# A change to a kernel

A Trainium2 kernel in raw Bass. Each change is traced through the code before it is run; then its result is given, and at the end why.

## The inputs

From the reference program:

~~~python
kernel_name = 'mk_seq_preln_d1_jaxref_r8_30e4da'
_drawn_inputs = setup_inputs
def setup_inputs(seed: int=0):
    np.random.seed(seed)
    _w = jnp.asarray
    def _L0_attn_setup():
        import math
        import jax, jax.numpy as jnp
        import numpy as np
        N_EMBD = 128
        N_HEAD = 16
        HEAD_DIM = N_EMBD // N_HEAD
        key = jax.random.key(seed)
        k1, k2, k3, k4, k5 = jax.random.split(key, 5)
        B, T, C = (1, 512, N_EMBD)
        s = 1.0 / math.sqrt(C)
        return {'x': jax.random.normal(k1, (B, T, C), dtype=jnp.float32), 'w_qkv': jax.random.normal(k2, (C, 3 * C), dtype=jnp.float32) * s, 'b_qkv': jnp.zeros((3 * C,), dtype=jnp.float32), 'w_proj': jax.random.normal(k3, (C, C), dtype=jnp.float32) * s, 'b_proj': jnp.zeros((C,), dtype=jnp.float32)}
    _L0_attn_in = _L0_attn_setup()
    def _L0_ffn_setup():
        import jax, jax.numpy as jnp
        import numpy as np
        B, S, D, H, E = (4, 256, 128, 512, 8)
        THRESHOLD = 0.5
        key = jax.random.key(seed)
        ks = jax.random.split(key, 7)
        s_in = 1.0 / np.sqrt(D)
        s_h = 1.0 / np.sqrt(H)
        return {'x': jax.random.normal(ks[0], (B, S, D), dtype=jnp.float32), 'Wg': jax.random.uniform(ks[1], (D, E), jnp.float32, -s_in, s_in), 'bg': jax.random.uniform(ks[2], (E,), jnp.float32, -s_in, s_in), 'W1': jax.random.uniform(ks[3], (E, D, H), jnp.float32, -s_in, s_in), 'b1': jax.random.uniform(ks[4], (E, H), jnp.float32, -s_in, s_in), 'W2': jax.random.uniform(ks[5], (E, H, D), jnp.float32, -s_h, s_h), 'b2': jax.random.uniform(ks[6], (E, D), jnp.float32, -s_h, s_h)}
    _L0_ffn_in = _L0_ffn_setup()
    _d = {'L0_attn_x': _L0_attn_in['x'], 'L0_attn_w_qkv': _L0_attn_in['w_qkv'], 'L0_attn_b_qkv': _L0_attn_in['b_qkv'], 'L0_attn_w_proj': _L0_attn_in['w_proj'], 'L0_attn_b_proj': _L0_attn_in['b_proj'], 'L0_ffn_Wg': _L0_ffn_in['Wg'], 'L0_ffn_bg': _L0_ffn_in['bg'], 'L0_ffn_W1': _L0_ffn_in['W1'], 'L0_ffn_b1': _L0_ffn_in['b1'], 'L0_ffn_W2': _L0_ffn_in['W2'], 'L0_ffn_b2': _L0_ffn_in['b2']}
    _x0 = _d['L0_attn_x']
    _d['L0_attn_x'] = jax.random.normal(jax.random.fold_in(jax.random.key(seed), 1), (8, 512, 128), dtype=_x0.dtype)
    del _x0
    return _d
def setup_inputs(seed=0):
    import zlib
    import numpy as np
    out = dict(_drawn_inputs(seed))
    spreads = {'L0_attn_b_qkv': (0.0, 0.1), 'L0_attn_b_proj': (0.0, 0.1)}
    factors = {}
    for name, (base, spread) in spreads.items():
        noise = np.random.default_rng([zlib.crc32(name.encode()), seed]).standard_normal(out[name].shape)
        drawn = base * np.exp(spread * noise) if base else spread * noise
        out[name] = jnp.asarray(drawn.astype(out[name].dtype))
    for name, factor in factors.items():
        out[name] = (out[name] * factor).astype(out[name].dtype)
    return out
~~~

## The kernel

This version passes the check below. Parts that the changes do not touch are left out, as marked.

~~~python
from contextlib import ExitStack
import numpy as np
import concourse.bass as bass
from concourse import mybir
F32 = mybir.dt.float32
F32R = mybir.dt.float32r
BF16 = mybir.dt.bfloat16
ALU = mybir.AluOpType
ACT = mybir.ActivationFunctionType
AX = mybir.AxisListType
BATCH, T, C = 8, 512, 128
HEADS, HD = 16, 8
EXPERTS, HIDDEN = 8, 512
P = 128
TB = T // P
HC = HIDDEN // P
SLOTS = EXPERTS * HC
PAIRS = HEADS // 2
GROUPS, GH = 4, 4
EPS = 1e-5
SCALE = float(HD) ** -0.5
MASKED = -1e38
Q_PART = (0, 0, 1)
K_PART = (0, 1, 0)
M_ROW = 3
M_STEP = 16
B1_ROWS = 64 + EXPERTS
STACK_DMAS = 4
MAX_UNITS = ([(3, (j,)) for j in range(GH)] + [(20, (j,)) for j in range(GH)]
             + [(1, (0, 2)), (1, (1, 3))])
EXP_UNITS = ([((j, 0),) for j in range(GH)] + [((j, 1), (j, 3)) for j in range(GH)]
             + [((0, 2), (2, 2)), ((1, 2), (3, 2))])
N_U = len(MAX_UNITS)
CHUNK_END = (3, 7, 9)
UNITS_PER_SEQ = GROUPS * N_U
RING = 7
EARLY_RING = RING + 1
PT_SLOTS = 14
POOL_SPLITS = [s for s in range(SLOTS) if s % 2 == 1]
VECTOR_SPLITS = [s for s in range(SLOTS) if s not in POOL_SPLITS]
EXP_LAG = 12
HEAD_LAG, HEAD_UNITS = 16, 40
FFN_LAG = 55
PER_UNIT = SLOTS / UNITS_PER_SEQ
UNIT_COST = 230
ENTER = {"full": 190, "mask": 92, "scores": 190, "pv": 98}
SWITCH_DUE = 0.3
PV_DUE = 2
AFTER_PE, AFTER_OTHERS, AFTER_DMA = 175, 85, 2000
def visits():
    units = [(i, g, u) for i in range(BATCH) for g in range(GROUPS) for u in range(N_U)]
    result, done = [], 0
    for k in range(0, len(units) + EXP_LAG, 2):
        lag = HEAD_LAG if k <= HEAD_UNITS else EXP_LAG
        while done < k - lag:
            result.append(([], [("ex", *n) for n in units[done:done + 2]]))
            done += 2
        ex = units[done:done + 2] if done <= k - lag else []
        done += len(ex)
        result.append(([("max", *n) for n in units[k:k + 2]], [("ex", *n) for n in ex]))
    return result
def work_items():
    work, latest = {}, {}
    def put(engine, item, due, cost, *before):
        before = [b for b in before if b[1][1] is None or b[1][1] >= 0]
        if (engine, item[0]) in latest and item[0] not in ("max", "ex"):
            before.append(("turn", (engine, latest[(engine, item[0])])))
        latest[(engine, item[0])] = item
        work[(engine, item)] = (due, cost, before)
# ... lines 70 to 91 left out
    for i in range(BATCH):
# ... lines 93 to 115 left out
        for g in range(GROUPS):
# ... lines 117 to 136 left out
            put("sp", ("mrow", i, g), at, 1200, ("act", ("nm", i, g)))
            for c in range(3):
                at = t0 + 8 * g + PER_UNIT * (CHUNK_END[c] + EXP_LAG) + .5
                put("pool", ("causal", i, g, c), at, (650, 1300, 650)[c],
                    ("act", ("exp", i, g, CHUNK_END[c])), ("act", ("exp", i, g, CHUNK_END[c] - 1)))
            put("pe", ("pv", i, g), at + .5, 2290, *[("pool", ("causal", i, g, c)) for c in range(3)],
                ("pe", ("oT", *ago[2])), ("dve", ("v", i)))
            put("act", ("og", i, g), at + .6, 600, ("pe", ("pv", i, g)), ("pe", ("oT", *ago[2])))
            put("pe", ("oT", i, g), at + 1, 450, ("act", ("og", i, g)))
            put("dve", ("oT", i, g), at + 1.1, 550, ("pe", ("oT", i, g)), ("pe", ("OT", i - 1)))
        put("pe", ("OT", i), at + 1.5, 450, *[("dve", ("oT", i, g)) for g in range(GROUPS)])
        put("act", ("OT", i), at + 1.6, 600, ("pe", ("OT", i)), ("pe", ("proj", i - 1)))
        put("pe", ("proj", i), at + 1.7, 900, ("act", ("OT", i)))
        put("dve", ("proj", i), at + 1.8, 700, ("pe", ("proj", i)), ("pool", ("xbp", i)),
            ("dve", ("yT", i - 2)))
        put("dve", ("ln2a", i), at + 1.9, 1100, ("dve", ("proj", i)))
        put("dve", ("ln2b", i), at + 1.9, 600, ("dve", ("ln2a", i)))
# ... lines 154 to 198 left out
def emptied_by(item):
    kind = item[0]
    if kind == "max":
        return "dve", ("smax", *item[1:])
    if kind == "ex":
        return "act", ("exp", *item[1:])
    if kind in ("q", "k"):
        return "dve", (kind + "lo", item[1])
    if kind == "pv":
        return "act", ("og", *item[1:])
    if kind == "z":
        return ("act", ("hall", *item[1:])) if item[2] in POOL_SPLITS else ("dve", ("hlo", *item[1:]))
    return ("act" if kind in ("nm", "OT", "gate") else "dve"), item
def list_schedule():
    work = work_items()
    missing, opens = {}, {}
    for key, (_, _, before) in work.items():
        before = {b for b in before if b in work or b[0] == "turn"}
# ... lines 217 to 223 left out
    holder, turns, use = [None] * EARLY_RING, [0] * EARLY_RING, {}
    banks = EARLY_RING
    emptier = {}
    form = "full"
    score_visits = visits()
    def at(time, what, key):
        events.append((time, what, key))
        events.sort(key=lambda event: event[0])
    def fill(item):
        free = [n for n in range(banks) if holder[n] is None]
        bank = min(free, key=lambda n: turns[n])
        holder[bank] = item
        emptier[emptied_by(item)] = bank
        use[item] = (bank, turns[bank])
        turns[bank] += 1
    def start(now, engine, key):
        nonlocal form, banks
        cost = work[key][1]
        item = key[1]
        if item == ("x2T", 0):
            banks = RING
        if engine == "pe":
            new = "pv" if item[0] == "pv" else "full"
            if form != new:
                cost += ENTER[new]
            form = new
            if item[0] != "y":
                fill(item)
        order[engine].append(item)
        ready[engine].remove(key)
        idle[engine] = False
        at(now + cost, "idle", engine)
        at(now + cost, "turn", key)
        late = {"pe": AFTER_PE, "sp": AFTER_DMA}.get(engine, AFTER_OTHERS)
        at(now + cost + late, "done", key)
    def start_scores(now, mx, ex):
        nonlocal form
        cost = ENTER["scores"] if form != "scores" else 0
        form = "scores"
        for unit in (*mx, *ex):
            fill(unit)
            ready["pe"].remove(("pe", unit))
        cost += UNIT_COST * (2 if mx and ex and (mx[0][2] - ex[0][2]) % 2 == 0 else 1)
        for unit in ex:
            at(now + cost + AFTER_PE, "done", ("pe", unit))
        if mx:
            form = "full"
            cost += ENTER["mask"]
            for unit in mx:
                cost += UNIT_COST // (4 if unit[3] < GH else 2)
                at(now + cost + AFTER_PE, "done", ("pe", unit))
        order["pe"].append(("S", [m[1:] for m in mx], [x[1:] for x in ex]))
        idle["pe"] = False
        at(now + cost, "idle", "pe")
    def pick_pe(now):
        free = holder[:banks].count(None)
        best = pv = None
        for key in ready["pe"]:
            item = key[1]
            due = work[key][0]
            if item[0] in ("max", "ex"):
                continue
            if item[0] == "pv":
                if free and (pv is None or due < pv[0]):
                    pv = (due, key)
                continue
            if item[0] != "y" and not free:
                continue
            if item == ("x2T", 0) and None not in holder[:RING]:
                continue
            if item == ("z", 0, 0) and any(holder[RING:]):
                continue
            due += SWITCH_DUE if form != "full" else 0
            if best is None or due < best[0]:
                best = (due, key)
        if pv and (best is None or pv[0] + (PV_DUE if form == "full" else 0) < best[0]):
            best = pv
        if score_visits:
            mx, ex = score_visits[0]
            if free >= len(mx) + len(ex) and all(("pe", unit) in ready["pe"] for unit in (*mx, *ex)):
                due = min(work[("pe", unit)][0] for unit in (*mx, *ex))
                due += SWITCH_DUE if form == "full" else 0
                if best is None or due < best[0]:
                    if pv and form == "full" and free > len(mx) + len(ex):
                        start(now, "pe", pv[1])
                        return
                    start_scores(now, *score_visits.pop(0))
                    return
        if best is not None:
            start(now, "pe", best[1])
# ... lines 314 to 318 left out
        for engine in ready:
# ... lines 320 to 340 left out
ORDER, RING_USE, RING_TURNS, SPAN = list_schedule()
def block_program(nc, x, w_qkv, b_qkv, w_proj, b_proj, w_gate, b_gate, w1, b1, w2, b2, out):
    gates_dram = nc.dram_tensor("gates", [EXPERTS, T], F32).ap()
    with ExitStack() as ctx:
        def sb(name, shape, dt=F32):
            return ctx.enter_context(nc.sbuf_tensor(name, shape, dt))
        def bank(name):
            return ctx.enter_context(nc.psum_tensor(name, [P, T], F32))
        def sem(name):
            return ctx.enter_context(nc.semaphore(name))
# ... lines 351 to 354 left out
        mask16 = sb("mask16", [P, 2, P], BF16)
        mhalf = sb("mhalf", [P, TB])
        wqkv_in = sb("wqkv_in", [P, 3 * C])
        wqk_hi = sb("wqk_hi", [P, 2, C], F32R)
        wqk_lo = sb("wqk_lo", [P, 2, C], F32R)
        bqk = sb("bqk", [P, 2])
        bv = sb("bv", [P, C])
        wp = sb("wp", [P, C])
        bp = sb("bp", [P, C])
        wg_in = sb("wg_in", [P, EXPERTS])
        bg_in = sb("bg_in", [P, EXPERTS])
        wg_new = sb("wg_new", [P, EXPERTS])
        wg_hi = sb("wg_hi", [P, P], F32R)
# ... lines 368 to 385 left out
        v_sb = sb("v_sb", [P, TB, HEADS, 32])
        pm = sb("pm", [P, 2, 2, TB])
        negmax = sb("negmax", [P, GROUPS, TB, 2, 2])
        nm = sb("nm", [P, P], F32R)
        nmT = sb("nmT", [8 * TB, 2, P], F32R)
        pt = sb("pt", [P, PT_SLOTS, T])
        o_grp = sb("o_grp", [P, 2, T])
        rden = sb("rden", [P, TB, GH])
        o_tok = sb("o_tok", [P, TB, C])
        oT = sb("oT", [P, T])
        x1 = sb("x1", [P, 2, TB, C])
        x2n = xn
        x2T_hi = sb("x2T_hi", [P, 2, T], F32R)
        x2T_lo = sb("x2T_lo", [P, 2, T], F32R)
# ... lines 400 to 417 left out
        s_vset = sem("s_vset")
# ... lines 419 to 423 left out
        s_small = sem("s_small")
# ... lines 425 to 441 left out
        s_stack = [sem(f"s_stack{g}") for g in range(GROUPS)]
        s_merge = sem("s_merge")
        s_nmstep = sem("s_nmstep")
        s_nm = sem("s_nm")
        s_mrow = [sem(f"s_mrow{g}") for g in range(GROUPS)]
        s_causal = sem("s_causal")
        s_rden = sem("s_rden")
        s_x2n = sem("s_x2n")
        s_x2hi = sem("s_x2hi")
        s_prob = sem("s_prob")
        s_gw = sem("s_gw")
        s_gout = sem("s_gout")
        s_wb = [sem(f"s_wb{n}") for n in range(4)]
# ... lines 455 to 460 left out
        def wait(eng, s, n):
            if n > 0:
                eng.wait_ge(s, n)
        def full(*use):
            bank, turn = RING_USE[use]
            return s_full[bank], turn + 1
        def emptied(*use):
            bank, turn = RING_USE[use]
            return s_free[bank], turn + 1
        def bank_of(*use):
            return ring[RING_USE[use][0]]
        def free_sem(*use):
            return s_free[RING_USE[use][0]]
        def wait_split(eng, f, s):
            if s in VECTOR_SPLITS:
                eng.wait_ge(*emptied("z", f, s))
            else:
                eng.wait_ge(s_hlo_pool, f * len(POOL_SPLITS) + POOL_SPLITS.index(s) + 1)
        x_v = x.rearrange("b (t p) c -> b p t c", p=P)
        out_v = out.rearrange("b (t p) c -> b p t c", p=P)
        block = ctx.enter_context(nc.Block())
        @block.sync
        def _(sp):
            sp.dma_start(x_in[:, 0], x_v[0]).then_inc(s_x[0], 16)
            sp.dma_start(w1_in[:], w1.rearrange("e d h -> d e h")).then_inc(s_w1, 16)
            sp.wait_ge(s_b1zero, 1)
            for k in range(3):
                sp.dma_start(b1_in[32 * k:32 * k + EXPERTS, :], b1).then_inc(s_b1load, 16)
            sp.dma_start(x_in[:, 1], x_v[1]).then_inc(s_x[1], 16)
            sp.dma_start(bv[:], b_qkv[2 * C:].rearrange("(a c) -> a c", a=1)
                         .broadcast_to([P, C])).then_inc(s_small, 16)
            sp.dma_start(bp[:], b_proj.rearrange("(a c) -> a c", a=1)
                         .broadcast_to([P, C])).then_inc(s_small, 16)
            sp.dma_start(wp[:], w_proj).then_inc(s_small, 16)
            sp.dma_start(wg_in[:], w_gate).then_inc(s_small, 16)
            sp.dma_start(bg_in[:], b_gate.rearrange("(a e) -> a e", a=1)
                         .broadcast_to([P, EXPERTS])).then_inc(s_small, 16)
            sp.dma_start(b2_in, b2).then_inc(s_small, 16)
            for w in ORDER["sp"]:
                kind, i = w[0], w[1]
# ... lines 501 to 504 left out
                elif kind == "stack":
# ... lines 506 to 508 left out
                    if i:
                        sp.wait_ge(*emptied("ex", i - 1, g, N_U - 1))
                    else:
                        sp.wait_ge(s_stackset, 3)
# ... lines 513 to 647 left out
        def _(act):
# ... lines 649 to 655 left out
            for w in ORDER["act"]:
                kind, i = w[0], w[1]
                if kind == "w1":
                    act.wait_ge(*full("w1", i))
                    b = bank_of("w1", i)
                    sc.activation(w1_hi[:, i * T:(i + 1) * T], b[:], ACT.Copy).then_inc(s_w1hi, 1)
                elif kind == "w2":
                    act.wait_ge(s_w2, 16)
                    sc.activation(w2_hi[:, i * T:(i + 1) * T], w2_in[:, i, :],
                                  ACT.Copy).then_inc(s_w2hi, 1)
                elif kind == "xT":
                    act.wait_ge(*full("xT", i))
                    b = bank_of("xT", i)
                    if i:
                        act.wait_ge(*full("k", i - 1))
                        act.wait_ge(*full("v", i - 1))
                    sc.activation(xT_hi[:], b[:], ACT.Copy).then_inc(s_xTact, 1)
                    sc.activation(xT[:], b[:], ACT.Copy).then_inc(s_xTact, 1)
                elif kind in ("q", "k"):
                    qk = int(kind == "k")
# ... lines 676 to 681 left out
                    sc.activation(parts[:, 2 * qk, :], b[:], ACT.Identity,
                                  bias=bqk[:, qk:qk + 1]).then_inc(s_qkhi, 1)
                elif kind == "nm":
                    g = w[2]
# ... lines 686 to 690 left out
                    sc.activation(nmT[:, g % 2, :], b[0:8 * TB, 0:P],
                                  ACT.Copy).then_inc(free_sem("nm", i, g), 1)
                elif kind == "exp":
                    g, u = w[2], w[3]
                    act.wait_ge(*full("ex", i, g, u))
                    b = bank_of("ex", i, g, u)
                    n = i * GROUPS + g
                    if u == 0 and n >= 2:
                        act.wait_ge(*full("pv", *divmod(n - 2, GROUPS)))
                    elif u == 4 and n >= 1:
                        act.wait_ge(*full("pv", *divmod(n - 1, GROUPS)))
                    slot = 4 * (g % 2) + u if u < 4 else 4 + u
                    sc.activation(pt[:, slot, :], b[:], ACT.Exp, scale=SCALE
                                  ).then_inc(free_sem("ex", i, g, u), 1)
                elif kind == "og":
                    g = w[2]
                    n = i * GROUPS + g
                    act.wait_ge(*full("pv", i, g))
                    if n >= 2:
                        act.wait_ge(*full("oT", (n - 2) // GROUPS, (n - 2) % GROUPS))
                    sc.activation(o_grp[:, g % 2, :], bank_of("pv", i, g)[:],
                                  ACT.Copy).then_inc(free_sem("pv", i, g), 1)
                elif kind == "OT":
                    act.wait_ge(*full("OT", i))
                    b = bank_of("OT", i)
                    if i:
                        act.wait_ge(*full("proj", i - 1))
                    sc.activation(oT[:], b[:], ACT.Copy).then_inc(free_sem("OT", i), 1)
                elif kind == "x2T":
                    act.wait_ge(*full("x2T", i))
# ... lines 721 to 723 left out
                    sc.activation(x2T_hi[:, i % 2, :], b[:], ACT.Identity,
                                  bias=1.0).then_inc(s_x2hi, 1)
                elif kind == "gate":
                    act.wait_ge(*full("gate", i))
                    b = bank_of("gate", i)
                    wait(act, s_gw, i)
                    sc.activation(g_tanh[0:EXPERTS, :], b[0:EXPERTS, :], ACT.Tanh,
                                  scale=0.5).then_inc(free_sem("gate", i), 1)
                elif kind == "hhi":
                    s = w[2]
# ... lines 734 to 737 left out
                elif kind == "hall":
                    s = w[2]
                    n = POOL_SPLITS.index(s)
                    wait(act, s_hlo_pool, i * len(POOL_SPLITS) + n)
                    sc.activation(h_all[:], bank_of("z", i, s)[:],
                                  ACT.Relu).then_inc(free_sem("z", i, s), 1)
        @block.vector
        def _(dve):
            v = nc.vector
            v.memset(b1_in[:], 0.0).then_inc(s_b1zero, 1)
            blocks = stack[:].bitcast(F32).rearrange("p a b n t -> p (a b) n t")
            v.memset(blocks[:, :, 0, :], 0.0).then_inc(s_stackset, 1)
            v.memset(blocks[:, :, 1, :], 1.0).then_inc(s_stackset, 1)
            v.memset(nm[:].bitcast(F32), 0.0).then_inc(s_stackset, 1)
            def prepare_small_weights():
                dve.wait_ge(s_wqkv, 16)
                for qk in range(2):
                    src = wqkv_in[:, qk * C:(qk + 1) * C].rearrange("p (g n r) -> p g r n",
                                                                   g=GROUPS, n=2)
                    hi = wqk_hi[:, qk, :].rearrange("p (g r n) -> p g r n", g=GROUPS, n=2)
                    lo = wqk_lo[:, qk, :].rearrange("p (g r n) -> p g r n", g=GROUPS, n=2)
                    v.tensor_copy(hi, src).then_inc(s_wset, 1)
                    dve.wait_ge(s_wset, 2 * qk + 1)
                    v.tensor_tensor(lo, src, hi.bitcast(F32), ALU.subtract).then_inc(s_wset, 1)
                v.memset(wg_hi[:].bitcast(F32), 0.0).then_inc(s_wset, 1)
                v.memset(wg_lo[:].bitcast(F32), 0.0).then_inc(s_wset, 1)
            def normalise(n, i, src, dst, step):
                if step == "a":
                    for t in range(TB):
                        v.bn_stats(stats[:, n, t, :], src[:, t, :]).then_inc(s_stats[n], 1)
                elif step == "b":
                    dve.wait_ge(s_stats[n], (i + 1) * TB)
                    for t in range(TB):
                        v.bn_aggr(mv[:, n, t, :], stats[:, n, t, :]).then_inc(s_aggr[n], 1)
                else:
                    dve.wait_ge(s_rs[n], i + 1)
                    done = s_x2n if n else s_xn
                    for t in range(TB):
                        v.tensor_scalar(dst[:, t, :], src[:, t, :], mv[:, n, t, 0:1],
                                        rstd[:, n, t:t + 1], ALU.subtract,
                                        ALU.mult).then_inc(done, 1)
            for w in ORDER["dve"]:
                kind, i = w[0], w[1] if len(w) > 1 else None
                if kind == "wqk":
                    prepare_small_weights()
                elif kind == "small":
# ... lines 784 to 786 left out
                    v.scalar_tensor_tensor(out=wg_new[:], in0=bg_in[:], scalar=1.0 / C,
                                           in1=b[:, 0:EXPERTS], op0=ALU.mult,
                                           op1=ALU.add).then_inc(s_wset, 1)
                    dve.wait_ge(s_wset, 7)
                    v.tensor_copy(wg_hi[:, 0:EXPERTS], wg_new[:]).then_inc(s_wset, 1)
                    dve.wait_ge(s_wset, 8)
                    v.tensor_tensor(wg_lo[:, 0:EXPERTS], wg_new[:],
                                    wg_hi[:, 0:EXPERTS].bitcast(F32),
                                    ALU.subtract).then_inc(s_wset, 1)
                    v.tensor_copy(b2_cols[:], b[:, P:P + EXPERTS]).then_inc(free_sem("small", None), 1)
                elif kind == "vset":
                    v.memset(v_sb[:], 0.0).then_inc(s_vset, 1)
                    dve.wait_ge(s_vset, 1)
                    v.memset(v_sb[:, :, :, HD:HD + 1], 1.0).then_inc(s_vset, 1)
                elif kind == "b1":
                    dve.wait_ge(s_b1load, 3 * 16)
                    v.tensor_copy(b1_parts, b1_in[:]).then_inc(s_b1, 1)
                    dve.wait_ge(s_b1, 1)
                    v.tensor_tensor(b1_in[:], b1_in[:], b1_parts, ALU.subtract).then_inc(s_b1, 1)
                    dve.wait_ge(s_b1, 2)
# ... lines 807 to 811 left out
                elif kind == "w1":
# ... lines 813 to 815 left out
                    v.tensor_tensor(w1_lo[:, i * T:(i + 1) * T], b[:],
                                    w1_hi[:, i * T:(i + 1) * T].bitcast(F32),
                                    ALU.subtract).then_inc(free_sem("w1", i), 1)
                elif kind[:3] == "ln1":
                    if kind == "ln1a":
# ... lines 821 to 834 left out
                elif kind == "xT":
# ... lines 836 to 838 left out
                    v.tensor_tensor(xT_lo[:], b[:], xT_hi[:].bitcast(F32),
                                    ALU.subtract).then_inc(free_sem("xT", i), 1)
                elif kind in ("qlo", "klo"):
                    qk = int(kind == "klo")
# ... lines 843 to 845 left out
                    v.scalar_tensor_tensor(out=parts[:, 2 * qk + 1, :], in0=b[:],
                                           scalar=bqk[:, qk:qk + 1],
                                           in1=parts[:, 2 * qk, :].bitcast(F32), op0=ALU.add,
                                           op1=ALU.subtract).then_inc(free_sem(kind[0], i), 1)
                elif kind == "v":
                    dve.wait_ge(*full("v", i))
                    b = bank_of("v", i)
                    if i:
                        dve.wait_ge(*full("pv", i - 1, GROUPS - 1))
                    if i == 0:
                        dve.wait_ge(s_vset, 2)
                        dve.wait_ge(s_small, 6 * 16)
                    v.tensor_tensor(v_sb[:, :, :, 0:HD],
                                    b[:].rearrange("p (t h d) -> p t h d", t=TB, d=HD),
                                    bv[:].rearrange("p (a h d) -> p a h d", a=1, d=HD)
                                    .broadcast_to([P, TB, HEADS, HD]),
                                    ALU.add).then_inc(free_sem("v", i), 1)
                elif kind == "smax":
                    g, u = w[2], w[3]
                    dve.wait_ge(*full("max", i, g, u))
                    b = bank_of("max", i, g, u)
                    qb, heads = MAX_UNITS[u]
                    j = heads[0]
# ... lines 869 to 877 left out
                    v.tensor_reduce(dst, src, AX.X, ALU.max,
                                    negate=True).then_inc(free_sem("max", i, g, u), 1)
                elif kind == "merge":
                    g = w[2]
# ... lines 882 to 884 left out
                                    ALU.min).then_inc(s_merge, 1)
                    v.tensor_copy(negmax[:, g, 0], pm[:, :, :, 3]).then_inc(s_merge, 1)
                elif kind == "oT":
                    g = w[2]
                    dve.wait_ge(*full("oT", i, g))
                    b = bank_of("oT", i, g)
                    o = b[:].rearrange("p (t h d) -> p t h d", t=TB, h=GH)
                    if i and g == 0:
                        dve.wait_ge(*full("OT", i - 1))
                    v.reciprocal(rden[:], o[:, :, :, HD]).then_inc(s_rden, 1)
                    dve.wait_ge(s_rden, i * GROUPS + g + 1)
                    v.tensor_tensor(o_tok[:, :, g * GH * HD:(g + 1) * GH * HD]
                                    .rearrange("p t (h d) -> p t h d", h=GH),
                                    o[:, :, :, 0:HD],
                                    rden[:].rearrange("p t (h a) -> p t h a", a=1)
                                    .broadcast_to([P, TB, GH, HD]),
                                    ALU.mult).then_inc(free_sem("oT", i, g), 1)
                elif kind == "proj":
                    dve.wait_ge(*full("proj", i))
                    b = bank_of("proj", i)
                    dve.wait_ge(s_xbp, i + 1)
                    v.tensor_tensor(x1[:, i % 2], b[:].rearrange("p (t c) -> p t c", t=TB), x_bp[:],
                                    ALU.add).then_inc(free_sem("proj", i), 1)
                elif kind == "x2T":
                    dve.wait_ge(*full("x2T", i))
                    b = bank_of("x2T", i)
                    dve.wait_ge(s_x2hi, i + 1)
                    v.scalar_tensor_tensor(out=x2T_lo[:, i % 2, :], in0=b[:], scalar=1.0,
                                           in1=x2T_hi[:, i % 2, :].bitcast(F32), op0=ALU.add,
                                           op1=ALU.subtract).then_inc(free_sem("x2T", i), 1)
                elif kind == "gate":
                    dve.wait_ge(*emptied("gate", i))
                    wait(dve, s_gout, 16 * i)
                    v.tensor_scalar(g_w[0:EXPERTS, :], g_tanh[0:EXPERTS, :], 0.5, 0.5, ALU.mult,
                                    ALU.add).then_inc(s_prob, 1)
                    dve.wait_ge(s_prob, i + 1)
                    v.scalar_tensor_tensor(out=g_w[0:EXPERTS, :], in0=g_tanh[0:EXPERTS, :],
                                           scalar=0.0, in1=g_w[0:EXPERTS, :],
                                           op0=ALU.is_gt, op1=ALU.mult).then_inc(s_gw, 1)
                elif kind == "hlo":
                    s = w[2]
                    dve.wait_ge(s_hhi, i * SLOTS + s + 1)
                    wait(dve, s_y, i * SLOTS + s - 2)
                    v.scalar_tensor_tensor(out=h_lo[:, (i * SLOTS + s) % 3, :],
                                           in0=bank_of("z", i, s)[:], scalar=0.0,
                                           in1=h_hi[:, (i * SLOTS + s) % 3, :].bitcast(F32),
                                           op0=ALU.max, op1=ALU.subtract
                                           ).then_inc(free_sem("z", i, s), 1)
                elif kind == "term":
                    e = w[2]
# ... lines 935 to 951 left out
        def _(pe):
            mm = nc.tensor.matmul
            def next_bank(*use):
                bank, turn = RING_USE[use]
                wait(pe, s_free[bank], turn)
                return ring[bank]
            def full_sem(*use):
                return s_full[RING_USE[use][0]]
            def split_matmul(dst, hi, lo, x_hi, x_lo):
                mm(dst, hi, x_lo, start=True, stop=False)
                mm(dst, lo, x_hi, start=False, stop=False)
                return mm(dst, hi, x_hi, start=False, stop=True)
            def four_transposes(dst, src, identity):
                for t in range(TB):
                    last = nc.tensor.transpose(dst[:, t * P:(t + 1) * P], src(t), identity)
                return last
            def head_rows(g, j):
                r = 64 * (g % 2) + 32 * (j % 2)
                return stack[r:r + 32, g // 2, j // 2]
# ... lines 971 to 983 left out
            def exp_pieces(unit, b):
                i, g, u = unit
                pieces, col = [], 0
                for j, kb in EXP_UNITS[u]:
                    rows = head_rows(g, j)
                    n = T - kb * P
                    pieces.append((b[:, col:col + n], rows[:, 1, kb * P:(kb + 1) * P],
                                   rows[:, 0, kb * P:]))
                    col += n
                return pieces
            def scores(mx, ex):
                for i, g, u in mx:
                    if i == 0 and u == 0:
                        pe.wait_ge(s_mask, 4)
                    if u == 0:
                        pe.wait_ge(s_stack[g], 16 * STACK_DMAS * (i + 1))
                for i, g, u in ex:
                    if u == 0:
                        pe.wait_ge(s_mrow[g], 2 * 16 * (i + 1))
                units = [(False, unit, max_pieces(unit, next_bank("max", *unit))) for unit in mx]
                units += [(True, unit, exp_pieces(unit, next_bank("ex", *unit))) for unit in ex]
                for k in range(2):
                    for last_form, unit, pieces in units:
                        if k >= len(pieces):
                            continue
                        out_, lhsT, rhs = pieces[k]
                        stop = last_form and k == len(pieces) - 1
                        last = mm(out_, lhsT, rhs, start=(k == 0), stop=stop, skip_group_check=True)
                        if stop:
                            last.then_inc(full_sem("ex", *unit), 1)
                for unit in mx:
                    blocks = bank_of("max", *unit)[:].rearrange("p (n k) -> p n k", k=P)
                    qb = MAX_UNITS[unit[2]][0]
                    if qb == 3:
                        dst, mask = blocks[:, 3, :], mask16[:, 0, :]
                    elif qb == 20:
                        dst, mask = blocks[:, 2:4, :], mask16[:]
                    else:
                        dst, mask = blocks[:, 1::2, :], mask16[:]
                    mm(dst, ident16[:], mask, start=False, stop=True,
                       skip_group_check=True).then_inc(full_sem("max", *unit), 1)
            for w in ORDER["pe"]:
                kind = w[0]
                i = w[1] if len(w) > 1 else None
                if kind == "S":
                    scores(w[1], w[2])
                    continue
                if kind != "y":
                    b = next_bank(*w)
                    done = full_sem(*w)
                if kind == "small":
                    pe.wait_ge(s_small, 6 * 16)
                    pe.wait_ge(s_center, 1)
                    nc.tensor.transpose(b[:, P:P + EXPERTS], b2_in, ident[0:EXPERTS, 0:EXPERTS])
                    mm(b[:, 0:EXPERTS], center[:], wg_in[:], start=True,
                       stop=True).then_inc(done, 1)
                elif kind == "w1":
                    pe.wait_ge(s_w1, 16)
                    pe.wait_ge(s_center, 5)
                    pe.wait_ge(s_b1, 5)
                    mm(b[:], sel[:, i, :], b1_parts, start=True, stop=False)
                    mm(b[:], center[:], w1_in[:, i, :], start=False, stop=True).then_inc(done, 1)
                elif kind == "xT":
                    if i == 0:
                        pe.wait_ge(s_ident, 3)
                    pe.wait_ge(s_xn, i * TB + TB)
                    four_transposes(b, lambda t: xn[:, t, :], ident[:]).then_inc(done, 1)
                elif kind in ("q", "k"):
                    qk = int(kind == "k")
# ... lines 1053 to 1055 left out
                    split_matmul(b[:], wqk_hi[:, qk, :], wqk_lo[:, qk, :], xT_hi[:],
                                 xT_lo[:]).then_inc(done, 1)
                elif kind == "v":
                    pe.wait_ge(s_xTact, 2 * i + 2)
                    for t in range(TB):
                        last = mm(b[:, t * P:(t + 1) * P], xT[:, t * P:(t + 1) * P],
                                  wqkv_in[:, 2 * C:], start=True, stop=True)
                    last.then_inc(done, 1)
                elif kind == "nm":
                    g = w[2]
                    pe.wait_ge(s_nm, i * GROUPS + g + 1)
                    if i == 0 and g == 0:
                        pe.wait_ge(s_stackset, 3)
                        pe.wait_ge(s_ident, 4)
                    mm(b[:, 0:P], nm[:], ident32[:], start=True, stop=True).then_inc(done, 1)
                elif kind == "pv":
                    g = w[2]
                    pe.wait_ge(s_causal, 4 * (i * GROUPS + g + 1))
                    pe.wait_ge(*emptied("v", i))
                    for kb in range(TB):
                        for j in range(GH):
                            u = next(k for k, pieces in enumerate(EXP_UNITS) if (j, kb) in pieces)
                            slot = 4 * (g % 2) + u if u < 4 else 4 + u
                            col = {0: 0, 1: 0, 3: 3 * P, 2: 2 * P * (j // 2)}[kb]
                            last = mm(b[32 * j:32 * j + 32, kb * P:], v_sb[:, kb, g * GH + j, :],
                                      pt[:, slot, col:col + T - kb * P],
                                      start=(kb == 0), stop=(kb == TB - 1), skip_group_check=True)
                    last.then_inc(done, 1)
                elif kind == "oT":
                    g = w[2]
                    pe.wait_ge(*emptied("pv", i, g))
                    four_transposes(b, lambda t: o_grp[:, g % 2, t * P:(t + 1) * P],
                                    ident[:]).then_inc(done, 1)
                elif kind == "OT":
                    pe.wait_ge(*emptied("oT", i, GROUPS - 1))
                    four_transposes(b, lambda t: o_tok[:, t, :], ident[:]).then_inc(done, 1)
                elif kind == "proj":
                    pe.wait_ge(*emptied("OT", i))
                    for t in range(TB):
                        last = mm(b[:, t * P:(t + 1) * P], oT[:, t * P:(t + 1) * P], wp[:],
                                  start=True, stop=True)
                    last.then_inc(done, 1)
                elif kind == "x2T":
                    pe.wait_ge(s_x2n, i * TB + TB)
                    four_transposes(b, lambda t: x2n[:, t, :], ident[:]).then_inc(done, 1)
                elif kind == "gate":
                    pe.wait_ge(*emptied("x2T", i))
                    if i == 0:
                        pe.wait_ge(*emptied("small", None))
                    split_matmul(b[:], wg_hi[:], wg_lo[:], x2T_hi[:, i % 2, :],
                                 x2T_lo[:, i % 2, :]).then_inc(done, 1)
                elif kind == "z":
                    s = w[2]
# ... lines 1109 to 1115 left out
                    split_matmul(b[:], w1_hi[:, s * P:(s + 1) * P],
                                 w1_lo[:, s * P:(s + 1) * P], x2T_hi[:, i % 2, :],
                                 x2T_lo[:, i % 2, :]).then_inc(done, 1)
                elif kind == "y":
                    s = w[2]
# ... lines 1121 to 1133 left out
_INS = ["L0_attn_x", "L0_attn_w_qkv", "L0_attn_b_qkv", "L0_attn_w_proj", "L0_attn_b_proj",
        "L0_ffn_Wg", "L0_ffn_bg", "L0_ffn_W1", "L0_ffn_b1", "L0_ffn_W2", "L0_ffn_b2"]
def kernel(**inputs):
# ... lines 1137 to 1140 left out
    for name in _INS:
        a = np.ascontiguousarray(inputs[name])
        arrays[f"in_{name}"] = a
        args.append(nc.dram_tensor(f"in_{name}", a.shape, mybir.dt.from_np(a.dtype),
                                   kind="ExternalInput").ap())
    out = nc.dram_tensor("out_x", (BATCH, T, C), F32, kind="ExternalOutput").ap()
# ... lines 1147 to 1150 left out
~~~

## The check

Each version is built for the chip and then run in the instruction-level simulator with its race detector on. The run must end, and the outputs must be finite and agree with the reference within bounds. A version can fail by a data race, a semaphore race, a deadlock, NaN or inf, wrong values, a read of memory that it has not written, or a refusal by the build. The simulator fills memory that was never written with NaN and refuses most reads of bytes that still belong to an earlier tile. The race detector takes semaphore waits and drains, with what follows from them, as order. Queue order serves between TensorE's matmuls and transposes, except in the row-tile case below; on another engine it does not order a compute instruction's write after an earlier compute instruction's read, whatever the distance. It also counts as data races, when nothing orders them, two engines on one PSUM bank and 32-partition quadrant, reads included; two matmuls from different row tiles of one tiling mode into one bank and quadrant; and two Pool instructions in which different Q7 cores both read or both write the same 16 partitions, the cores being counted from each operand's start partition. A wait on an engine's compute instruction covers its earlier compute instructions. Most reads of SBUF or PSUM bytes last written under another tensor's name are refused, padding included.

## Change 1, to the kernel above

~~~diff
--- before.py
+++ after.py
@@ -38,7 +38,7 @@
 PT_SLOTS = 14
 POOL_SPLITS = [s for s in range(SLOTS) if s % 2 == 1]
 VECTOR_SPLITS = [s for s in range(SLOTS) if s not in POOL_SPLITS]
-EXP_LAG = 12
+EXP_LAG = 14
 HEAD_LAG, HEAD_UNITS = 16, 40
 FFN_LAG = 55
 PER_UNIT = SLOTS / UNITS_PER_SEQ
@@ -140,11 +140,12 @@
                 put("pool", ("causal", i, g, c), at, (650, 1300, 650)[c],
                     ("act", ("exp", i, g, CHUNK_END[c])), ("act", ("exp", i, g, CHUNK_END[c] - 1)))
             put("pe", ("pv", i, g), at + .5, 2290, *[("pool", ("causal", i, g, c)) for c in range(3)],
-                ("pe", ("oT", *ago[2])), ("dve", ("v", i)))
-            put("act", ("og", i, g), at + .6, 600, ("pe", ("pv", i, g)), ("pe", ("oT", *ago[2])))
-            put("pe", ("oT", i, g), at + 1, 450, ("act", ("og", i, g)))
-            put("dve", ("oT", i, g), at + 1.1, 550, ("pe", ("oT", i, g)), ("pe", ("OT", i - 1)))
-        put("pe", ("OT", i), at + 1.5, 450, *[("dve", ("oT", i, g)) for g in range(GROUPS)])
+                ("dve", ("v", i)))
+            if g % 2:
+                put("act", ("og", i, g), at + .6, 600, ("pe", ("pv", i, g)), ("pe", ("oT", i - 1, g)))
+                put("pe", ("oT", i, g), at + 1, 450, ("act", ("og", i, g)))
+                put("dve", ("oT", i, g), at + 1.1, 860, ("pe", ("oT", i, g)), ("pe", ("OT", i - 1)))
+        put("pe", ("OT", i), at + 1.5, 450, ("dve", ("oT", i, 1)), ("dve", ("oT", i, 3)))
         put("act", ("OT", i), at + 1.6, 600, ("pe", ("OT", i)), ("pe", ("proj", i - 1)))
         put("pe", ("proj", i), at + 1.7, 900, ("act", ("OT", i)))
         put("dve", ("proj", i), at + 1.8, 700, ("pe", ("proj", i)), ("pool", ("xbp", i)),
@@ -205,7 +206,7 @@
     if kind in ("q", "k"):
         return "dve", (kind + "lo", item[1])
     if kind == "pv":
-        return "act", ("og", *item[1:])
+        return "act", ("og", item[1], item[2] | 1)
     if kind == "z":
         return ("act", ("hall", *item[1:])) if item[2] in POOL_SPLITS else ("dve", ("hlo", *item[1:]))
     return ("act" if kind in ("nm", "OT", "gate") else "dve"), item
@@ -230,6 +231,9 @@
         events.append((time, what, key))
         events.sort(key=lambda event: event[0])
     def fill(item):
+        if item[0] == "pv" and item[2] % 2:
+            use[item] = use[(*item[:2], item[2] - 1)]
+            return
         free = [n for n in range(banks) if holder[n] is None]
         bank = min(free, key=lambda n: turns[n])
         holder[bank] = item
@@ -275,6 +279,8 @@
         order["pe"].append(("S", [m[1:] for m in mx], [x[1:] for x in ex]))
         idle["pe"] = False
         at(now + cost, "idle", "pe")
+    def item_odd(pv):
+        return pv[1][1][2] % 2
     def pick_pe(now):
         free = holder[:banks].count(None)
         best = pv = None
@@ -284,7 +290,7 @@
             if item[0] in ("max", "ex"):
                 continue
             if item[0] == "pv":
-                if free and (pv is None or due < pv[0]):
+                if (free or item[2] % 2) and (pv is None or due < pv[0]):
                     pv = (due, key)
                 continue
             if item[0] != "y" and not free:
@@ -304,7 +310,7 @@
                 due = min(work[("pe", unit)][0] for unit in (*mx, *ex))
                 due += SWITCH_DUE if form == "full" else 0
                 if best is None or due < best[0]:
-                    if pv and form == "full" and free > len(mx) + len(ex):
+                    if pv and form == "full" and free + item_odd(pv) > len(mx) + len(ex):
                         start(now, "pe", pv[1])
                         return
                     start_scores(now, *score_visits.pop(0))
@@ -358,7 +364,7 @@
         wqk_hi = sb("wqk_hi", [P, 2, C], F32R)
         wqk_lo = sb("wqk_lo", [P, 2, C], F32R)
         bqk = sb("bqk", [P, 2])
-        bv = sb("bv", [P, C])
+        bv = sb("bv", [P, TB, C])
         wp = sb("wp", [P, C])
         bp = sb("bp", [P, C])
         wg_in = sb("wg_in", [P, EXPERTS])
@@ -390,7 +396,7 @@
         nmT = sb("nmT", [8 * TB, 2, P], F32R)
         pt = sb("pt", [P, PT_SLOTS, T])
         o_grp = sb("o_grp", [P, 2, T])
-        rden = sb("rden", [P, TB, GH])
+        rden = sb("rden", [P, TB, GH, 2])
         o_tok = sb("o_tok", [P, TB, C])
         oT = sb("oT", [P, T])
         x1 = sb("x1", [P, 2, TB, C])
@@ -445,6 +451,7 @@
         s_nm = sem("s_nm")
         s_mrow = [sem(f"s_mrow{g}") for g in range(GROUPS)]
         s_causal = sem("s_causal")
+        s_pv_even = sem("s_pv_even")
         s_rden = sem("s_rden")
         s_x2n = sem("s_x2n")
         s_x2hi = sem("s_x2hi")
@@ -471,6 +478,8 @@
             return ring[RING_USE[use][0]]
         def free_sem(*use):
             return s_free[RING_USE[use][0]]
+        def multiplied(n):
+            return full("pv", *divmod(n, GROUPS)) if n % 2 else (s_pv_even, n // 2 + 1)
         def wait_split(eng, f, s):
             if s in VECTOR_SPLITS:
                 eng.wait_ge(*emptied("z", f, s))
@@ -487,8 +496,8 @@
             for k in range(3):
                 sp.dma_start(b1_in[32 * k:32 * k + EXPERTS, :], b1).then_inc(s_b1load, 16)
             sp.dma_start(x_in[:, 1], x_v[1]).then_inc(s_x[1], 16)
-            sp.dma_start(bv[:], b_qkv[2 * C:].rearrange("(a c) -> a c", a=1)
-                         .broadcast_to([P, C])).then_inc(s_small, 16)
+            sp.dma_start(bv[:], b_qkv[2 * C:].rearrange("(a b c) -> a b c", a=1, b=1)
+                         .broadcast_to([P, TB, C])).then_inc(s_small, 16)
             sp.dma_start(bp[:], b_proj.rearrange("(a c) -> a c", a=1)
                          .broadcast_to([P, C])).then_inc(s_small, 16)
             sp.dma_start(wp[:], w_proj).then_inc(s_small, 16)
@@ -696,19 +705,18 @@
                     b = bank_of("ex", i, g, u)
                     n = i * GROUPS + g
                     if u == 0 and n >= 2:
-                        act.wait_ge(*full("pv", *divmod(n - 2, GROUPS)))
+                        act.wait_ge(*multiplied(n - 2))
                     elif u == 4 and n >= 1:
-                        act.wait_ge(*full("pv", *divmod(n - 1, GROUPS)))
+                        act.wait_ge(*multiplied(n - 1))
                     slot = 4 * (g % 2) + u if u < 4 else 4 + u
                     sc.activation(pt[:, slot, :], b[:], ACT.Exp, scale=SCALE
                                   ).then_inc(free_sem("ex", i, g, u), 1)
                 elif kind == "og":
                     g = w[2]
-                    n = i * GROUPS + g
                     act.wait_ge(*full("pv", i, g))
-                    if n >= 2:
-                        act.wait_ge(*full("oT", (n - 2) // GROUPS, (n - 2) % GROUPS))
-                    sc.activation(o_grp[:, g % 2, :], bank_of("pv", i, g)[:],
+                    if i:
+                        act.wait_ge(*full("oT", i - 1, g))
+                    sc.activation(o_grp[:, g // 2, :], bank_of("pv", i, g)[:],
                                   ACT.Copy).then_inc(free_sem("pv", i, g), 1)
                 elif kind == "OT":
                     act.wait_ge(*full("OT", i))
@@ -749,6 +757,7 @@
             v.memset(blocks[:, :, 0, :], 0.0).then_inc(s_stackset, 1)
             v.memset(blocks[:, :, 1, :], 1.0).then_inc(s_stackset, 1)
             v.memset(nm[:].bitcast(F32), 0.0).then_inc(s_stackset, 1)
+            v_of = v_sb[:].rearrange("p t (a o j) d -> p (t a) o j d", o=2, j=GH)
             def prepare_small_weights():
                 dve.wait_ge(s_wqkv, 16)
                 for qk in range(2):
@@ -797,7 +806,9 @@
                 elif kind == "vset":
                     v.memset(v_sb[:], 0.0).then_inc(s_vset, 1)
                     dve.wait_ge(s_vset, 1)
-                    v.memset(v_sb[:, :, :, HD:HD + 1], 1.0).then_inc(s_vset, 1)
+                    for o in range(2):
+                        v.memset(v_of[:, :, o, :, (HD + 1) * o + HD:(HD + 1) * (o + 1)],
+                                 1.0).then_inc(s_vset, 1)
                 elif kind == "b1":
                     dve.wait_ge(s_b1load, 3 * 16)
                     v.tensor_copy(b1_parts, b1_in[:]).then_inc(s_b1, 1)
@@ -853,13 +864,14 @@
                     if i:
                         dve.wait_ge(*full("pv", i - 1, GROUPS - 1))
                     if i == 0:
-                        dve.wait_ge(s_vset, 2)
+                        dve.wait_ge(s_vset, 3)
                         dve.wait_ge(s_small, 6 * 16)
-                    v.tensor_tensor(v_sb[:, :, :, 0:HD],
-                                    b[:].rearrange("p (t h d) -> p t h d", t=TB, d=HD),
-                                    bv[:].rearrange("p (a h d) -> p a h d", a=1, d=HD)
-                                    .broadcast_to([P, TB, HEADS, HD]),
-                                    ALU.add).then_inc(free_sem("v", i), 1)
+                    src = b[:].rearrange("p (n o j d) -> p n o j d", o=2, j=GH, d=HD)
+                    bias = bv[:].rearrange("p t (a o j d) -> p (t a) o j d", o=2, j=GH, d=HD)
+                    for o in range(2):
+                        last = v.tensor_tensor(v_of[:, :, o, :, (HD + 1) * o:(HD + 1) * o + HD],
+                                               src[:, :, o], bias[:, :, o], ALU.add)
+                    last.then_inc(free_sem("v", i), 1)
                 elif kind == "smax":
                     g, u = w[2], w[3]
                     dve.wait_ge(*full("max", i, g, u))
@@ -888,17 +900,19 @@
                     g = w[2]
                     dve.wait_ge(*full("oT", i, g))
                     b = bank_of("oT", i, g)
-                    o = b[:].rearrange("p (t h d) -> p t h d", t=TB, h=GH)
-                    if i and g == 0:
+                    o = b[:].rearrange("p (t j d) -> p t j d", t=TB, j=GH)
+                    if i and g == 1:
                         dve.wait_ge(*full("OT", i - 1))
-                    v.reciprocal(rden[:], o[:, :, :, HD]).then_inc(s_rden, 1)
-                    dve.wait_ge(s_rden, i * GROUPS + g + 1)
-                    v.tensor_tensor(o_tok[:, :, g * GH * HD:(g + 1) * GH * HD]
-                                    .rearrange("p t (h d) -> p t h d", h=GH),
-                                    o[:, :, :, 0:HD],
-                                    rden[:].rearrange("p t (h a) -> p t h a", a=1)
-                                    .broadcast_to([P, TB, GH, HD]),
-                                    ALU.mult).then_inc(free_sem("oT", i, g), 1)
+                    v.reciprocal(rden[:], o[:, :, :, HD:2 * HD + 2:HD + 1]).then_inc(s_rden, 1)
+                    dve.wait_ge(s_rden, 2 * i + g // 2 + 1)
+                    for k in range(2):
+                        n = (g - 1 + k) * GH * HD
+                        last = v.tensor_tensor(o_tok[:, :, n:n + GH * HD]
+                                               .rearrange("p t (j d) -> p t j d", j=GH),
+                                               o[:, :, :, (HD + 1) * k:(HD + 1) * k + HD],
+                                               rden[:, :, :, k:k + 1].broadcast_to([P, TB, GH, HD]),
+                                               ALU.mult)
+                    last.then_inc(free_sem("oT", i, g), 1)
                 elif kind == "proj":
                     dve.wait_ge(*full("proj", i))
                     b = bank_of("proj", i)
@@ -1028,9 +1042,10 @@
                 if kind == "S":
                     scores(w[1], w[2])
                     continue
-                if kind != "y":
-                    b = next_bank(*w)
-                    done = full_sem(*w)
+                if kind == "pv" and w[2] % 2:
+                    b, done = bank_of(*w), full_sem(*w)
+                elif kind != "y":
+                    b, done = next_bank(*w), full_sem(*w)
                 if kind == "small":
                     pe.wait_ge(s_small, 6 * 16)
                     pe.wait_ge(s_center, 1)
@@ -1079,12 +1094,13 @@
                             col = {0: 0, 1: 0, 3: 3 * P, 2: 2 * P * (j // 2)}[kb]
                             last = mm(b[32 * j:32 * j + 32, kb * P:], v_sb[:, kb, g * GH + j, :],
                                       pt[:, slot, col:col + T - kb * P],
-                                      start=(kb == 0), stop=(kb == TB - 1), skip_group_check=True)
-                    last.then_inc(done, 1)
+                                      start=(kb == 0 and g % 2 == 0),
+                                      stop=(kb == TB - 1 and g % 2 == 1), skip_group_check=True)
+                    last.then_inc(done if g % 2 else s_pv_even, 1)
                 elif kind == "oT":
                     g = w[2]
                     pe.wait_ge(*emptied("pv", i, g))
-                    four_transposes(b, lambda t: o_grp[:, g % 2, t * P:(t + 1) * P],
+                    four_transposes(b, lambda t: o_grp[:, g // 2, t * P:(t + 1) * P],
                                     ident[:]).then_inc(done, 1)
                 elif kind == "OT":
                     pe.wait_ge(*emptied("oT", i, GROUPS - 1))
~~~

### Trace

1. The hunks, in order:
 - `EXP_LAG` goes from 12 to 14, which feeds `visits()` and due times.
 - `work_items`: `pv` loses its `oT` dependency. `og`, PE `oT` and DVE `oT` exist only for odd g. `OT` depends on DVE `oT` 1 and 3.
 - `emptied_by("pv")` names `og` with `item[2] | 1`.
 - `fill`: an odd `pv` shares the even one's bank and turn. `item_odd` and two tests in `pick_pe` allow for that.
 - `bv` becomes [P, TB, C], with its DMA. `rden` becomes [P, TB, GH, 2].
 - New semaphore `s_pv_even` and helper `multiplied`.
 - ACT `exp` and `og`: waits change, and the `o_grp` slot becomes g//2.
 - DVE: view `v_of`, ones columns, the `v` add in two halves, `oT` in two halves.
 - PE: bank choice, `pv` flags and increment, `oT` source slot.

2. `visits()` with lag 14. There are 320 units, and k runs 0, 2, ..., 332.
 - At k=40 the lag is 16: done=24, `ex` takes 24 and 25, and done becomes 26.
 - At k=42 the lag is 14, so `done < 28` adds one ex-only visit (26, 27), then `ex` takes 28 and 29.
 - At k=332, 332-14=318, so units 318 and 319 are issued. Each unit appears once.
 - ex(i,g,0) comes 14 units after max(i,g,0), past the ten max units that `nm` needs. ex(i-1,g,9) is issued at offset 8+14=22 of the 40 before max(i,g,0), so the stack reload does not depend on a later visit. Lag 16 already ran in the head, so 14 lies between two lags in use.

3. Schedule of the shared bank. Could the odd `fill` run before the even entry exists? `put` adds a "turn" edge from the previous `pv`, so pv(i,0) starts before pv(i,1), and `use[(*item[:2], item[2] - 1)]` is present.
 - `emptier[emptied_by(item)]` is set by the even one, to ("act", ("og", i, 1)) or the g=3 form, and those items exist.
 - The code that frees holders is left out. It has a valid key for each bank.
 - In `item_odd(pv)`, pv is (due, ("pe", ("pv", i, g))), so `pv[1][1][2]` is g.

4. Can the held bank starve the schedule? A visit takes at most four banks of seven, one bank is held across a pair, and an odd `pv` needs none: `(free or item[2] % 2)`. The next even `pv` cannot start before the odd one.
 - ("z", 0, 0) waits while `holder[RING:]` is occupied. If a pair holds bank 7, its odd `pv` and `og` do not depend on z, so it clears.
 - Dependencies in left-out lines that name an even `oT` would be dropped by `b in work`. No deadlock is visible here.

5. Semaphore counts of the pair. Even `pv` calls `next_bank`, waiting `s_free[bank] >= turn`, and increments only `s_pv_even`. Odd `pv` takes `bank_of` and increments `s_full[bank]`. `og` then increments `s_free[bank]` once. That is one full and one free per turn, matching `turn + 1`.
 - `multiplied(n)`: n=0 waits `s_pv_even` >= 1, n=2 waits 2, n=30 waits 16. Sixteen even `pv` items exist.
 - n=1 waits full("pv",0,1), the odd one. Only TensorE increments `s_pv_even`, in order, so no two increments can meet a wait in either order.
 - exp for group 2, u=0, waits pv 0; exp for group 1, u=4, waits pv 0. Both guard `pt` slots correctly, and neither waits on an odd `pv` that needs that same exp.

6. Accumulation. For g=0, kb=0 each j writes `b[32*j:32*j+32, 0:]` with start, over all 512 columns; later kb have start=False. For g=1 every start is False. The Trainium skill's PSUM page states that a start clears the bits of the bank in the quadrants written and that later writes add where the bits are set.
 - Each quadrant gets its own start from its own j. Matmuls between the two `pv` items write other banks, because the pair still holds its bank. The second group therefore adds.
 - All these matmuls contract 128 partitions, so no different row tiles meet in one bank.

7. Columns of `v_sb`. Head h = 8a+4o+j, so o is g%2.
 - The ones memset for o=0 covers 8:9; for o=1, 17:18. The v values cover 0:8 and 9:17. The rest stays zero from the full memset, ordered by `dve.wait_ge(s_vset, 1)`.
 - In a 32-row block: even output in rows 0-7, even denominator in 8, odd output in 9-16, odd denominator in 17. An even head adds zero to rows 9-17, and an odd head adds zero to rows 0-8, provided `pt` is finite.
 - `s_vset` reaches 3 (one, then two), and `v` waits 3.

8. The `v` add. `v_of[:, :, o, :, ...]` is [P, 8, 4, 8], with (t a) merging strides 512 and 256. `src` is 512 = 8·2·4·8 with n = 2t+a, and `bias` has the same shape. Each operand has three free dims, and only one is in PSUM.
 - `bv` is 4·128 columns, filled by the broadcast DMA and covered by `s_small` 6*16; the DMA count is unchanged.
 - Only the second add increments; a wait on it covers the first. The overwrite for batch i waits full("pv", i-1, 3), the last reader in TensorE order.

9. `og` and `o_grp`. g=1 uses slot 0 and g=3 slot 1; each waits full("oT", i-1, g), its slot's last reader. PE `oT` waits emptied("pv", i, g) and reads `g // 2`. This closes.

10. DVE `oT`. `HD:2*HD+2:HD+1` is 8:18:9, giving columns 8 and 17, shape [P,4,4,2], which equals `rden`. Waits on `s_rden`: g=1 gives 2i+1, g=3 gives 2i+2; there are two increments per batch.
 - k=0 reads 0:8 and k=1 reads 9:17. For g=1, n is 0 and 32; for g=3, 64 and 96. All 128 columns of `o_tok` are written.
 - `OT` waits emptied("oT", i, 3), which covers both items, and batch i+1 waits full("OT", i) at g==1, its first write.

11. Is the rewrite of `rden` ordered after the multiplies that read it? reciprocal(i+1,1) follows the wait on full("OT", i), whose PE side waited for the multiply of (i,3).
 - reciprocal(i,3) waits full("oT", i, 3). About twenty units of scores, plus z work, lie between the two `oT` items on PE. Their `next_bank` waits reuse banks that DVE empties after oT(i,1), and a wait on a DVE instruction covers its earlier ones. The generated order is not printed, so a small doubt remains, although the distance is now two groups instead of one.

12. Space: `bv` grows by 1.5 KiB and `rden` by 64 bytes per partition. The full total cannot be formed from the printed lines.

13. Weighing: no fault was met. The riskiest new access is the odd `pv` matmul adding into the bank without its own start or bank wait. It is closed by `use[item] = use[(*item[:2], item[2] - 1)]`, start only at even g, and the bank being freed only by the odd `og`. The remaining doubt is the unprinted schedule code. The forecast is a pass.

Verdict before the run: it passes the check (chance of passing: 85 in 100).

### Result

The version passed the check.

## Why change 1 passed

A near version failed with a data race:

~~~text
PsumBankConflict: PSUM bank conflict (core 0): PE WRITE(ring5) and the earlier Activation READ(ring5) both use PSUM bank 5, partitions 0-31, and nothing orders them: the earlier instruction is Activation instruction #59 and engine PE is only synchronized with Activation instructions through #56.
Prior Instruction I-1880 : ACT Activation wait:S[s_full5]>=6 out=[dt.float32@o_grp_set+512:[[1024, 128], [1, 512]]] in=[dt.float32@ring5_set:[[512, 128], [1, 512]], 0, 1, 0] func=ActivationFunctionType.Copy  update:S[s_free5]++1
[cut]
~~~

From that version to this one (the hunks that bear on the fault; 10 others are left out):

~~~diff
--- before.py
+++ after.py
@@ -452,4 +452,5 @@
         s_mrow = [sem(f"s_mrow{g}") for g in range(GROUPS)]
         s_causal = sem("s_causal")
+        s_pv_even = sem("s_pv_even")
         s_rden = sem("s_rden")
         s_x2n = sem("s_x2n")
@@ -478,4 +479,6 @@
         def free_sem(*use):
             return s_free[RING_USE[use][0]]
+        def multiplied(n):
+            return full("pv", *divmod(n, GROUPS)) if n % 2 else (s_pv_even, n // 2 + 1)
         def wait_split(eng, f, s):
             if s in VECTOR_SPLITS:
@@ -703,7 +706,7 @@
                     n = i * GROUPS + g
                     if u == 0 and n >= 2:
-                        act.wait_ge(*full("pv", *divmod(n - 2, GROUPS)))
+                        act.wait_ge(*multiplied(n - 2))
                     elif u == 4 and n >= 1:
-                        act.wait_ge(*full("pv", *divmod(n - 1, GROUPS)))
+                        act.wait_ge(*multiplied(n - 1))
                     slot = 4 * (g % 2) + u if u < 4 else 4 + u
                     sc.activation(pt[:, slot, :], b[:], ACT.Exp, scale=SCALE
@@ -1035,7 +1043,8 @@
                     scores(w[1], w[2])
                     continue
-                if kind != "y":
-                    b = next_bank(*w)
-                    done = full_sem(*w)
+                if kind == "pv" and w[2] % 2:
+                    b, done = bank_of(*w), full_sem(*w)
+                elif kind != "y":
+                    b, done = next_bank(*w), full_sem(*w)
                 if kind == "small":
                     pe.wait_ge(s_small, 6 * 16)
@@ -1086,10 +1095,11 @@
                             last = mm(b[32 * j:32 * j + 32, kb * P:], v_sb[:, kb, g * GH + j, :],
                                       pt[:, slot, col:col + T - kb * P],
-                                      start=(kb == 0), stop=(kb == TB - 1), skip_group_check=True)
-                    last.then_inc(done, 1)
+                                      start=(kb == 0 and g % 2 == 0),
+                                      stop=(kb == TB - 1 and g % 2 == 1), skip_group_check=True)
+                    last.then_inc(done if g % 2 else s_pv_even, 1)
                 elif kind == "oT":
                     g = w[2]
                     pe.wait_ge(*emptied("pv", i, g))
-                    four_transposes(b, lambda t: o_grp[:, g % 2, t * P:(t + 1) * P],
+                    four_transposes(b, lambda t: o_grp[:, g // 2, t * P:(t + 1) * P],
                                     ident[:]).then_inc(done, 1)
                 elif kind == "OT":
~~~

The place most easily broken is the bank that two `pv` items share. `fill` gives an odd `pv` the even one's bank and turn, so one turn may add only one to `s_full[bank]`. `last.then_inc(done if g % 2 else s_pv_even, 1)` does that: the even half signals on its own semaphore, and `og`, waiting `full("pv", i, g)` with odd g, starts only after the odd half's last matmul.

The near version had `last.then_inc(done, 1)` for both halves, while `RING_USE` still gave them one turn. An even half could then satisfy the `og` wait. The message fits: the Activation Copy into `o_grp_set+512` waits `S[s_full5]>=6` and reads `ring5`, and a PE write to `ring5` has nothing ordering it after that read. The write is likely the odd `pv`; the message does not name its instruction. Its `next_bank` call waits only for the turn both halves share, so it cannot wait for that `og`.

In the kernel before the change each `pv` had its own turn and its own `og`.

The deciding rule is in the message and the check: two engines on one bank and quadrant need an order. The Trainium skill's PSUM page says such a collision is a hardware error. The near version's odd half also kept `start=(kb == 0)`, which would discard the even half's sums; that outcome is not run.

The trace in hindsight. Step 5 decided it: "one full and one free per turn, matching `turn + 1`", with the even half on `s_pv_even`. Recounted, sixteen even `pv` items exist, and `multiplied(30)` waits for 16, for n=31 at `u == 4`. Step 6 closed the other risk, that the odd half must add without a start of its own.

Step 11 rested partly on a guess about the unprinted order when `rden` is rewritten for g=3; the pass settles it for this schedule in the simulator. Steps 3 and 4 rested on the left-out lines that free holders, and step 12 on a total that cannot be formed; the pass settles these for the build and the simulator.

To carry over. When two producers come to share one bank and one turn, count the increments per turn on the semaphore the reader waits for. Where that wait counts one increment per turn, as `turn + 1` does here, only the last producer may signal it; waits on the earlier producer then go to another semaphore, here `s_pv_even`.
